# A change to a kernel

A Trainium2 kernel in raw Bass. Each change is traced through the code before it is run; then its result is given, and at the end why.

## The inputs

From the reference program:

~~~python
kernel_name = 'mk_seq_postln_d2_jaxref_r8_168c80'
~~~

The reference program's inputs, by name, type and shape:

~~~text
L0_attn_x: float32 [4, 512, 256]
L0_attn_wq: float32 [256, 256]
L0_attn_wk: float32 [256, 64]
L0_attn_wv: float32 [256, 64]
L0_attn_wo: float32 [256, 256]
L0_ffn_gate_w: float32 [256, 8]
L0_ffn_w1: float32 [8, 256, 128]
L0_ffn_b1: float32 [8, 128]
L0_ffn_w2: float32 [8, 128, 256]
L0_ffn_b2: float32 [8, 256]
L0_ffn_shared_w1: float32 [256, 256]
L0_ffn_shared_b1: float32 [256]
L0_ffn_shared_w2: float32 [256, 256]
L0_ffn_shared_b2: float32 [256]
L1_attn_Wq: float32 [256, 1536]
L1_attn_Wk: float32 [256, 1536]
L1_attn_Wv: float32 [256, 384]
L1_attn_Wb: float32 [256, 12]
L1_attn_Wa: float32 [256, 12]
L1_attn_Wg: float32 [256, 384]
L1_attn_Wo: float32 [384, 256]
L1_attn_conv_wq: float32 [1536, 4]
L1_attn_conv_wk: float32 [1536, 4]
L1_attn_conv_wv: float32 [384, 4]
L1_attn_A_log: float32 [12]
L1_attn_dt_bias: float32 [12]
L1_attn_norm_w: float32 [32]
L1_ffn_gate_w: float32 [16, 256]
L1_ffn_w_gate: float32 [16, 256, 176]
L1_ffn_w_up: float32 [16, 256, 176]
L1_ffn_w_down: float32 [16, 176, 256]
L1_ffn_sw_gate: float32 [256, 352]
L1_ffn_sw_up: float32 [256, 352]
L1_ffn_sw_down: float32 [352, 256]
~~~

## The kernel

This version passes the check below. Parts that the changes do not touch are left out, as marked.

~~~python
import numpy as np
from contextlib import ExitStack
import concourse.bass as bass
from concourse import mybir
F32 = mybir.dt.float32
BF16 = mybir.dt.bfloat16
ALU = mybir.AluOpType
ACT = mybir.ActivationFunctionType
AX = mybir.AxisListType
P = 128
BATCH, T, C = 4, 512, 256
NT = T // P
TILES = BATCH * NT
CK = C // P
EPS_LN = 1e-5
A_HEADS, A_KV, A_D, WINDOW = 16, 4, 16, 32
A_ROT = A_HEADS + A_KV
# ... lines 18 to 22 left out
NEG = -1.0e30
# ... lines 24 to 31 left out
    inv = (np.float32(1.0) / np.float32(10000.0) ** (np.arange(0, A_D, 2, dtype=np.float32) / np.float32(A_D))).astype(np.float32)
# ... lines 33 to 37 left out
    later = (w >= q // WINDOW * WINDOW) & (w <= q)
    first = np.where(q < WINDOW, w <= q, (w >= q // WINDOW * WINDOW - HALF) & (w <= q - HALF))
    later, first = (np.where(m, 0.0, NEG) for m in (later, first))
# ... lines 41 to 49 left out
def layer0_attention(nc, d):
    ctx, sems = ExitStack(), []
    with ctx:
        def sb(name, shape, dt=F32):
            return ctx.enter_context(nc.sbuf_tensor("a_" + name, shape, dt))
        def pb(name, shape, dt=F32):
            return ctx.enter_context(nc.psum_tensor("a_" + name, shape, dt))
        def sem(name):
            sems.append(nc.alloc_semaphore("a_" + name))
            return sems[-1]
        ident, identb = sb("ident", [P, P]), sb("identb", [P, P], BF16)
# ... lines 61 to 77 left out
        inv_z, scaled = sb("inv_z", [P, 2, NT, 4]), sb("scaled", [P, 2, NT, 4, A_D])
# ... lines 79 to 81 left out
        rstd, mhalf = sb("rstd", [P, NT]), sb("mhalf", [P, NT])
        TB = [pb(f"turn{n}", [P, T]) for n in range(2)]
        AB = [pb(f"acc{n}", [P, 2, T]) for n in range(2)]
        CB = [pb(f"out{n}", [P, T]) for n in range(2)]
        TBh = [t[:].bitcast(BF16) for t in TB]
        loaded, x_in, x_turned, xT_ready = sem("loaded"), sem("x_in"), sem("x_turned"), sem("xT_ready")
        projected, split, chain, v_copied = sem("projected"), sem("split"), sem("chain"), sem("v_copied")
# ... lines 89 to 94 left out
        var_ready, rstd_ready, ln_done, stored, ones = sem("var_ready"), sem("rstd_ready"), sem("ln_done"), sem("stored"), sem("ones")
# ... lines 96 to 179 left out
                def weigh(h):
                    pe.wait_ge(expd, 2 * A_HEADS * b + 2 * h + 2)
                    if h % 4 == 0 and h:
                        pe.wait_ge(ot_ready, 2 * A_KV * b + h // 2)
                    p0, p1 = probs[:, h % 2, 0, :], probs[:, h % 2, 1, :]
                    past = [p1[:, 0:T], p1[:, T:T + 384], p0[:, T:T + 256], p0[:, T + 256:T + 384]]
                    rows = slice(32 * (h % 4), 32 * (h % 4) + 32)
                    for j in range(NT):
                        nc.tensor.matmul(CB[0][rows, j * P:T], v_tile[:, j, h // 4, :], past[j], start=j == 0, stop=j == NT - 1)
                    for i in range(NT):
                        last = nc.tensor.matmul(CB[1][rows, i * P:(i + 1) * P], v_win[:, i, h // 4, :], p0[:, i * P:(i + 1) * P],
                                                start=True, stop=True)
                    last.then_inc(pv_done, 1)
# ... lines 193 to 396 left out
def layer0_experts(nc, d):
    ctx, sems = ExitStack(), []
    with ctx:
        def sb(name, shape, dt=F32):
            return ctx.enter_context(nc.sbuf_tensor("f_" + name, shape, dt))
        def pb(name, shape, dt=F32):
            return ctx.enter_context(nc.psum_tensor("f_" + name, shape, dt))
        def sem(name):
            sems.append(nc.alloc_semaphore("f_" + name))
            return sems[-1]
        ident = sb("ident", [P, P])
# ... lines 408 to 419 left out
        rstd, mhalf = sb("rstd", [P, NT]), sb("mhalf", [P, NT])
        TB = [pb(f"turn{n}", [P, T]) for n in range(2)]
        HB = [pb(f"hid{n}", [P, T]) for n in range(2)]
        YB = [pb(f"sum{n}", [P, NT, C]) for n in range(2)]
        loaded, x_in, x_turned, xT_ready, consts = sem("loaded"), sem("x_in"), sem("x_turned"), sem("xT_ready"), sem("consts")
        routed, shifted, exped, gated, g_turned, gT_ready = (sem(n) for n in ("routed", "shifted", "exped", "gated", "g_turned", "gT_ready"))
        hidden, gelued, summed, added, chain = (sem(n) for n in ("hidden", "gelued", "summed", "added", "chain"))
        var_ready, rstd_ready, ln_done, stored = (sem(n) for n in ("var_ready", "rstd_ready", "ln_done", "stored"))
# ... lines 428 to 470 left out
                def project(u):
                    chunks = range(F_SH) if u == 0 else [u + F_SH - 1]
                    pe.wait_ge(gelued, F_UNITS * b + chunks[-1] + 1)
                    pe.wait_ge(added, F_SUMS * b + max(u - 1, 0))
                    for t in range(NT):
                        for n in chunks:
                            last = nc.tensor.matmul(YB[u % 2][:, t, :], h[:, n % 4, t * P:(t + 1) * P], w2[:, n, :],
                                                    start=n == chunks[0], stop=u > 0)
                        if u == 0:
                            last = nc.tensor.matmul(YB[0][:, t, :], gatesT[:, t * P:(t + 1) * P], b2[:], start=False, stop=True)
                    last.then_inc(summed, 1)
# ... lines 482 to 580 left out
D_H, D_K, D_V, TAPS = 12, 128, 32, 4
KDIM, VDIM = D_H * D_K, D_H * D_V
VC = VDIM // P
CH = NT
EPS_L2, EPS_RMS = 1e-6, 1e-5
BLK = 16
NB = P // BLK
H = P // 2
# ... lines 589 to 598 left out
def layer1_projections(nc, d):
    ctx, sems = ExitStack(), []
    with ctx:
        def sb(name, shape, dt=F32):
            return ctx.enter_context(nc.sbuf_tensor("p_" + name, shape, dt))
        def pb(name, shape, dt=F32):
            return ctx.enter_context(nc.psum_tensor("p_" + name, shape, dt))
        def sem(name):
            sems.append(nc.alloc_semaphore("p_" + name))
            return sems[-1]
        NG = VDIM + 2 * D_H
        ident = sb("ident", [P, P])
        upto, after, ones = sb("upto", [P, P]), sb("after", [P, P]), sb("ones", [P, P])
        w = sb("w", [P, CK, NG])
        x, xT, hT = sb("x", [P, NT, C]), sb("xT", [P, CK, T]), sb("hT", [P, CK, TILES * P])
# ... lines 614 to 616 left out
        beta, g = sb("beta", [P, D_H, TILES]), sb("g", [P, D_H, TILES])
# ... lines 618 to 620 left out
        conv, vT, v_tok = sb("conv", [P, 2, T]), sb("vT", [P, BATCH, T]), sb("v_tok", [P, TILES, P])
        TB = [pb(f"turn{n}", [P, T]) for n in range(2)]
        GB = [pb(f"gate{n}", [P, T]) for n in range(2)]
        VB = [pb(f"val{n}", [P, T]) for n in range(2)]
        loaded, x_in, x_turned, xT_ready, projected, silued, copied, gated, stored = (
            sem(n) for n in ("loaded", "x_in", "x_turned", "xT_ready", "projected", "silued", "copied", "gated", "stored"))
        chain, achain, summed, decayed, out = (sem(n) for n in ("chain", "achain", "summed", "decayed", "out"))
        w_in, v_proj, v_scaled, v_conv, v_silu, v_turned, v_out, v_stored, hT_ready = (
            sem(n) for n in ("w_in", "v_proj", "v_scaled", "v_conv", "v_silu", "v_turned", "v_out", "v_stored", "hT_ready"))
# ... lines 630 to 702 left out
        def _(act):
# ... lines 704 to 712 left out
            with act.Fori(0, VC) as m:
                act.wait_ge(w_in, 32 * m + 32)
                def silu(b):
                    act.wait_ge(v_conv, BATCH * m + b + 1)
                    nc.scalar.activation(vT[:, b, :], conv[:, b % 2, :], ACT.Silu).then_inc(v_silu, 1)
# ... lines 718 to 746 left out
        def _(dve):
# ... lines 748 to 759 left out
            with dve.Fori(0, VC) as m:
                dve.wait_ge(v_stored, 16 * m)
                for b in range(BATCH):
                    dve.wait_ge(v_scaled, BATCH * m + b + 1)
                    for j in range(1, TAPS):
                        dst = conv[:, b % 2, j:T]
# ... lines 766 to 791 left out
            for n in range(SERIES - 1, 0, -1):
                link(nc.vector.scalar_tensor_tensor(z[:], z[:], 1.0 / (2 * n + 1), q[:], ALU.add, ALU.mult))
            link(nc.vector.scalar_tensor_tensor(z[:], z[:], 1.0, s[:], ALU.add, ALU.mult))
            link(nc.vector.scalar_tensor_tensor(z[:], z[:], 2.0, acc[:], ALU.mult, ALU.add))
            link(nc.vector.tensor_scalar(z[:], z[:], -1.0, None, ALU.mult))
# ... lines 797 to 802 stand in the diff
        def sb(name, shape, dt=F32):
            return ctx.enter_context(nc.sbuf_tensor("d_" + name, shape, dt))
        def pb(name, shape, dt=F32):
            return ctx.enter_context(nc.psum_tensor("d_" + name, shape, dt))
        def sem(name):
            sems.append(nc.alloc_semaphore("d_" + name))
            return sems[-1]
        ident, identb = sb("ident", [P, P]), sb("identb", [P, P], BF16)
        upto, after, ones1 = sb("upto", [P, P]), sb("after", [P, P]), sb("ones1", [P, 1])
        past, pair = sb("past", [P, CH, P], BF16), sb("pair", [P, P])
        hT = sb("hT", [P, CK, TILES * P])
        decays = sb("decays", [P, 3, D_H, TILES])
        beta, g = sb("beta", [P, D_H, TILES]), sb("g", [P, D_H, TILES])
# ... lines 816 to 824 stand in the diff
        g_upto = sb("g_upto", [P, 2, CH, P])
        decay = sb("decay", [P, 2, CH, P])
        AT, qkT = sb("AT", [P, 2, TILES, P]), sb("qkT", [P, 2, TILES, P])
        blk, prod = sb("blk", [P, BLK, BLK]), sb("prod", [P, BLK, BLK])
# ... lines 829 to 855 stand in the diff
        v_d, gate_d, o_d = (d[n].rearrange("(t p) (h c) -> h p t c", p=P, c=D_V) for n in ("v", "gate", "o"))
        a_blk, u_blk, l_blk = d["a_blk"], d["u_blk"], d["l_blk"]
# ... lines 858 to 876 stand in the diff
            for dst, src in ((ident[:], d["c_ident"]), (identb[:], d["c_identb"]), (upto[:], d["c_upto"]), (after[:], d["c_after"]),
# ... lines 878 to 914 stand in the diff
                sp.wait_ge(inv_out, 32 * n + 32)
                for j in range(NB):
# ... lines 917 to 991 stand in the diff
                for b in range(BATCH):
                    pe.wait_ge(x1_e, BATCH * n + b + 1)
                    times(b, U16, X1).then_inc(u1, 1)
                for b in range(BATCH):
                    pe.wait_ge(u1_e, 2 * BATCH * n + b + 1)
                    times(b, X1, U16).then_inc(u1, 1)
# ... lines 998 to 1000 left out
                for b in range(BATCH):
                    pe.wait_ge(x2_e, BATCH * n + b + 1)
                    times(b, U, X2).then_inc(u2, 1)
                for b in range(BATCH):
                    pe.wait_ge(u2_e, 2 * BATCH * n + b + 1)
                    times(b, X2, U).then_inc(u2, 1)
                for b in range(BATCH):
# ... lines 1008 to 1014 stand in the diff
                    pe.sem_inc(carrier)
                    for c in range(CH):
# ... lines 1017 to 1034 stand in the diff
                            last = nc.tensor.matmul(LB[3][:, b, 0:D_V], k_tok[:, b * CH + c, :], eps[:, b, :], start=True, stop=True)
                        last.then_inc(added, 1)
# ... lines 1037 to 1069 stand in the diff
                        ins.then_inc(done, 1)
                q = [slice(32 * j, 32 * (j + 1)) for j in range(4)]
                lo, hi = slice(0, H), slice(H, P)
                rows = [slice(b * CH, (b + 1) * CH) for b in range(BATCH)]
# ... lines 1074 to 1080 left out
                for b in range(BATCH):
                    act.wait_ge(u2, 2 * BATCH * n + BATCH + b + 1)
                    cut(U[:, rows[b], :], LB[b], q[0], q[1])
                    cut(U[:, rows[b], :], LB[b], q[2], q[3], u2_e)
                for b in range(BATCH):
                    act.wait_ge(x3, BATCH * n + b + 1)
                    cut(X3[:, rows[b], :], LB[b], hi, lo, x3_e, sign=-1.0)
# ... lines 1088 to 1175 stand in the diff
                    left = blk[:, r, None, r + 1:BLK].broadcast_to([P, m, m])
                    right = inv[:, r + 1:BLK, r + 1:BLK].rearrange("p t c -> p c t")
                    nc.vector.tensor_tensor(prod[:, 0:m, 0:m], left, right, ALU.mult).then_inc(bchain, 1)
                    dve.wait_ge(bchain, (2 * BLK - 3) * n + 2 * m - 1)
                    ins = nc.vector.tensor_reduce(inv[:, r, r + 1:BLK], prod[:, 0:m, 0:m], AX.X, ALU.add, negate=True)
                    if r:
                        ins.then_inc(bchain, 1)
                        dve.wait_ge(bchain, (2 * BLK - 3) * n + 2 * m)
# ... lines 1184 to 1190 stand in the diff
                    dec = decays[:, 1, n, b * CH:(b + 1) * CH]
                    nc.vector.tensor_tensor(k_tok[:, rows[b], :], LB[b][:], dec[:, :, None].broadcast_to([P, CH, P]), ALU.mult).then_inc(k_ready, 1)
                for b in range(BATCH):
                    dve.wait_ge(x1, BATCH * n + b + 1)
                    nc.vector.tensor_tensor(X1[:, rows[b], :], LB[b][:], pair[:, None, :].broadcast_to([P, CH, P]), ALU.mult).then_inc(x1_e, 1)
                for b in range(BATCH):
                    dve.wait_ge(u1, 2 * BATCH * n + b + 1)
                    nc.vector.tensor_tensor(L[:, rows[b], :], LB[b][:], L16[:, rows[b], :], ALU.add).then_inc(u1_e, 1)
# ... lines 1199 to 1221 stand in the diff
                            dve.wait_ge(s_dec, (CH - 2) * n + c)
                            nc.vector.tensor_tensor(S[:], LB[3][:, :, 0:D_V], S_decayed[:], ALU.add).then_inc(s_ready, 1)
                        else:
                            nc.vector.tensor_copy(S[:], LB[3][:, :, 0:D_V]).then_inc(s_ready, 1)
                        dve.wait_ge(added, (2 * CH - 1) * n + 2 * c + 2)
                    else:
                        dve.wait_ge(added, (2 * CH - 1) * n + 2 * c + 1)
                    if c:
# ... lines 1230 to 1251 stand in the diff
M_C = -(-M_I // P)
M_CS = -(-M_IS // P)
SLOT = 6
# ... lines 1255 to 1269 left out
def layer1_output(nc, d):
    ctx, sems = ExitStack(), []
    with ctx:
        def sb(name, shape, dt=F32):
            return ctx.enter_context(nc.sbuf_tensor("m_" + name, shape, dt))
        def pb(name, shape, dt=F32):
            return ctx.enter_context(nc.psum_tensor("m_" + name, shape, dt))
        def sem(name):
            sems.append(nc.alloc_semaphore("m_" + name))
            return sems[-1]
        ident, before, ones = sb("ident", [P, P]), sb("before", [P, P], BF16), sb("ones", [P, P], BF16)
# ... lines 1281 to 1286 left out
        y, x3, x3T = sb("y", [P, NT, C]), sb("x3", [P, NT, C]), sb("x3T", [P, CK, T])
# ... lines 1288 to 1290 left out
        rstd, mhalf = sb("rstd", [P, NT]), sb("mhalf", [P, NT])
# ... lines 1292 to 1308 left out
        TB = [pb(f"turn{n}", [P, T]) for n in range(2)]
        GB = [pb(f"hid{n}", [P, T]) for n in range(4)]
# ... lines 1311 to 1323 left out
        w_in = [sem(f"e_w_in{s}") for s in range(2)]
# ... lines 1325 to 1332 left out
        def later(n, least=1):
            return not isinstance(n, int) or n >= least
# ... lines 1335 to 1379 left out
        def _(pe):
            pe.wait_ge(loaded, LOADED)
            pe.wait_ge(consts, 8)
            def project(b):
# ... lines 1384 to 1387 left out
                for k in range(VC):
                    bank = (TB[0], TB[1], GB[0])[k]
# ... lines 1390 to 1481 left out
            def project(b):
                act.wait_ge(o_turned, b + 1)
                for k in range(VC):
                    nc.scalar.activation(oT[:, k, :], (TB[0], TB[1], GB[0])[k][:], ACT.Copy).then_inc(oT_ready, 1)
# ... lines 1486 to 1746 left out
~~~

## The check

Each version is built for the chip and then run in the instruction-level simulator with its race detector on. The run must end, and the outputs must be finite and agree with the reference within bounds. A version can fail by a data race, a semaphore race, a deadlock, NaN or inf, wrong values, a read of memory that it has not written, or a refusal by the build. The simulator fills memory that was never written with NaN and refuses most reads of bytes that still belong to an earlier tile. The race detector takes semaphore waits and drains, with what follows from them, as order. Queue order serves between TensorE's matmuls and transposes, except in the row-tile case below; on another engine it does not order a compute instruction's write after an earlier compute instruction's read, whatever the distance. It also counts as data races, when nothing orders them, two engines on one PSUM bank and 32-partition quadrant, reads included; two matmuls from different row tiles of one tiling mode into one bank and quadrant; and two Pool instructions in which different Q7 cores both read or both write the same 16 partitions, the cores being counted from each operand's start partition. A wait on an engine's compute instruction covers its earlier compute instructions. Most reads of SBUF or PSUM bytes last written under another tensor's name are refused, padding included.

## Change 1, to the kernel above

~~~diff
--- before.py
+++ after.py
@@ -797,6 +797,7 @@
             nc.vector.tensor_tensor(g[:], z[:], decay_rate[:, :, None].broadcast_to([P, D_H, TILES]), ALU.mult).then_inc(g_ready, 1)
     nc.clear_and_free_semaphores(sems)
     nc.all_engine_barrier()
+KQ_BUFS = 3
 def layer1_delta_rule(nc, d):
     ctx, sems = ExitStack(), []
     with ctx:
@@ -816,9 +817,9 @@
         power = sb("power", [P, 2, TILES])
         w = sb("w", [P, 2, 2, CK, P])
         cw = sb("cw", [P, 2, 2, TAPS])
-        v_h, gate_h = sb("v_h", [P, 2, TILES, D_V]), sb("gate_h", [P, 2, TILES, D_V])
+        v_h, gate_h = sb("v_h", [P, 3, TILES, D_V]), sb("gate_h", [P, 3, TILES, D_V])
         conv = sb("conv", [P, 2, T])
-        kq = sb("kq", [P, 2, 2, BATCH, T])
+        kq = sb("kq", [P, KQ_BUFS, 2, BATCH, T])
         squares = sb("squares", [P, 2, 2, T])
         norm2, norm = sb("norm2", [P, 2, TILES]), sb("norm", [P, 2, 2, TILES])
         a = sb("a", [P, 2, TILES])
@@ -829,27 +830,29 @@
         inv, invT = sb("inv", [P, BLK, BLK]), sb("invT", [P, BLK, BLK])
         U16, L16 = sb("U16", [P, TILES, P]), sb("L16", [P, TILES, P])
         U, L = sb("U", [P, TILES, P]), sb("L", [P, TILES, P])
-        X1, X2, X3 = sb("X1", [P, TILES, P]), sb("X2", [P, TILES, P]), sb("X3", [P, TILES, P])
+        X1, X2 = sb("X1", [P, TILES, P]), sb("X2", [P, TILES, P])
+        X3 = X1
         k_tok = sb("k_tok", [P, TILES, P])
         R = sb("R", [P, BATCH, D_V])
         S, S_decayed = sb("S", [P, BATCH, D_V]), sb("S_decayed", [P, BATCH, D_V])
         eps, from_S = sb("eps", [P, BATCH, D_V]), sb("from_S", [P, BATCH, D_V])
-        o, o2 = sb("o", [P, TILES, D_V]), sb("o2", [P, TILES, D_V])
+        o = sb("o", [P, TILES, D_V])
         mean2 = sb("mean2", [P, TILES])
         mhalf = sb("mhalf", [P, TILES])
         o_out = sb("o_out", [P, TILES, D_V])
+        o2 = o_out
         PB = [pb(f"prep{n}", [P, T]) for n in range(2)]
         DB, NB_ = pb("dec", [P, T]), pb("nrm", [P, 2, TILES])
         LB = [pb(f"rec{n}", [P, CH, P]) for n in range(4)]
         (loaded, consts, w_in, v_in, proj, scaled, conved, silued, squared, norms, n_ready, pow_ready, gu_ready,
          diff, decayed, kk, attn, blk_out, blk_in, inverted, inv_out, inv_back, k_turned, k_ready, x1, x1_e, u1, u1_e, x2,
-         x2_e, u2, u2_e, x3, x3_e, u3, u3_e, from_s, r_ready, solved, eps_ready, added, s_ready, o_ready, s_dec, mean_ready,
-         rms_ready, o_done, stored, chain, bchain, rchain) = (sem(n) for n in (
+         x2_e, u2, u2_e, x3, x3_e, u3, u3_e, from_k, from_q, r_ready, solved, eps_ready, added, s_ready, o_ready, s_dec, mean_ready,
+         rms_ready, o_done, stored, cchain, nchain, bchain, rchain) = (sem(n) for n in (
             "loaded", "consts", "w_in", "v_in", "proj", "scaled", "conved", "silued", "squared", "norms", "n_ready", "pow_ready",
             "gu_ready", "diff", "decayed", "kk", "attn", "blk_out", "blk_in", "inverted", "inv_out",
             "inv_back", "k_turned", "k_ready", "x1", "x1_e", "u1", "u1_e", "x2", "x2_e", "u2", "u2_e", "x3", "x3_e", "u3",
-            "u3_e", "from_s", "r_ready", "solved", "eps_ready", "added", "s_ready", "o_ready", "s_dec", "mean_ready",
-            "rms_ready", "o_done", "stored", "chain", "bchain", "rchain"))
+            "u3_e", "from_k", "from_q", "r_ready", "solved", "eps_ready", "added", "s_ready", "o_ready", "s_dec", "mean_ready",
+            "rms_ready", "o_done", "stored", "cchain", "nchain", "bchain", "rchain"))
         carrier, sp_carrier = sem("carrier"), sem("sp_carrier")
         wkq = [d["L1_attn_Wk"].rearrange("(k p) (h c) -> h p k c", p=P, c=P), d["L1_attn_Wq"].rearrange("(k p) (h c) -> h p k c", p=P, c=P)]
         cwkq = [d["L1_attn_conv_wk"].rearrange("(h p) c -> h p c", p=P), d["L1_attn_conv_wq"].rearrange("(h p) c -> h p c", p=P)]
@@ -858,19 +861,6 @@
         by_b = lambda t, c: t.rearrange("p (b c) v -> p b c v", b=BATCH)[:, :, c, :]
         def decays_of(which, n, c):
             return decays[:, which, n, :].rearrange("p (b c) -> p b c", b=BATCH)[:, :, c:c + 1].broadcast_to([P, BATCH, D_V])
-        def later(n, least=1):
-            return not isinstance(n, int) or n >= least
-        def steps(eng, names):
-            prepare, recur, invert = names
-            prepare(0, 0)
-            invert(0, 0)
-            with eng.Fori(0, D_H // 2 - 1) as i:
-                for s in range(2):
-                    prepare(2 * i + s + 1, 1 - s)
-                    recur(2 * i + s, s, True)
-            prepare(D_H - 1, 1)
-            recur(D_H - 2, 0, True)
-            recur(D_H - 1, 1, False)
         block = ctx.enter_context(nc.Block())
         @block.sync
         def _(sp):
@@ -878,37 +868,30 @@
                              (past[:], d["c_past"]), (pair[:], d["c_pair"]), (hT[:], d["hT"]), (decays[:], d["decays"]),
                              (beta[:], d["beta"]), (g[:], d["g"])):
                 sp.dma_start(dst, src).then_inc(loaded, 16)
-            def load_weights(n, s):
-                if later(n, 2):
+            def load_weights(n):
+                if n >= 2:
                     sp.wait_ge(conved, 8 * n - 8)
                     sp.sem_inc(sp_carrier)
                 for i in range(2):
-                    sp.dma_start(w[:, s, i, :, :], wkq[i][n, :, :, :]).then_inc(w_in, 16)
-                    sp.dma_start(cw[:, s, i, :], cwkq[i][n, :, :]).then_inc(w_in, 16)
-            def prepare(n, s):
-                if later(n, 2):
-                    sp.wait_ge(o_done, n - 1)
+                    sp.dma_start(w[:, n % 2, i, :, :], wkq[i][n, :, :, :]).then_inc(w_in, 16)
+                    sp.dma_start(cw[:, n % 2, i, :], cwkq[i][n, :, :]).then_inc(w_in, 16)
+            def load_values(n):
+                if n >= 3:
+                    sp.wait_ge(o_done, n - 2)
                     sp.sem_inc(sp_carrier)
-                sp.dma_start(v_h[:, s, :, :], v_d[n, :, :, :]).then_inc(v_in, 16)
-                sp.dma_start(gate_h[:, s, :, :], gate_d[n, :, :, :]).then_inc(v_in, 16)
+                sp.dma_start(v_h[:, n % 3, :, :], v_d[n, :, :, :]).then_inc(v_in, 16)
+                sp.dma_start(gate_h[:, n % 3, :, :], gate_d[n, :, :, :]).then_inc(v_in, 16)
+            def spread_blocks(n):
                 sp.wait_ge(attn, 8 * n + 8)
                 for j in range(NB):
                     r = slice(BLK * j, BLK * (j + 1))
-                    sp.dma_start(a_blk[j, :, :, :].rearrange("c s t -> s c t"), AT[r, s, :, r]).then_inc(blk_out, 16)
+                    sp.dma_start(a_blk[j, :, :, :].rearrange("c s t -> s c t"), AT[r, n % 2, :, r]).then_inc(blk_out, 16)
                 sp.wait_ge(blk_out, 16 * NB * (n + 1))
                 sp.sem_inc(sp_carrier)
-                if later(n):
+                if n:
                     sp.wait_ge(inverted, 2 * n)
                 sp.dma_start(blk[:].rearrange("p s t -> p (s t)"), a_blk.rearrange("j c s t -> (j c) (s t)")).then_inc(blk_in, 16)
-                if not isinstance(n, int) or n < D_H - 1:
-                    load_weights(n + 1, 1 - s)
-            def recur(n, s, follow):
-                if follow:
-                    invert(n + 1, 1 - s)
-                sp.wait_ge(o_done, n + 1)
-                sp.sem_inc(sp_carrier)
-                sp.dma_start(o_d[n, :, :, :], o_out[:]).then_inc(stored, 16)
-            def invert(n, s):
+            def gather_blocks(n):
                 sp.wait_ge(inverted, 2 * n + 2)
                 sp.dma_start(u_blk.rearrange("j c s t -> (j c) (s t)"), inv[:].rearrange("p s t -> p (s t)")).then_inc(inv_out, 16)
                 sp.dma_start(l_blk.rearrange("j c s t -> (j c) (s t)"), invT[:].rearrange("p s t -> p (s t)")).then_inc(inv_out, 16)
@@ -917,75 +900,89 @@
                     r = slice(BLK * j, BLK * (j + 1))
                     sp.dma_start(U16[r, :, r], u_blk[j, :, :, :].rearrange("c s t -> s c t")).then_inc(inv_back, 16)
                     sp.dma_start(L16[r, :, r], l_blk[j, :, :, :].rearrange("c s t -> s c t")).then_inc(inv_back, 16)
-            load_weights(0, 0)
-            steps(sp, (prepare, recur, invert))
+            def store(n):
+                sp.wait_ge(o_done, n + 1)
+                sp.sem_inc(sp_carrier)
+                sp.dma_start(o_d[n, :, :, :], o_out[:]).then_inc(stored, 16)
+            load_weights(0)
+            load_weights(1)
+            for n in range(3):
+                load_values(n)
+            spread_blocks(0)
+            gather_blocks(0)
+            load_weights(2)
+            spread_blocks(1)
+            for n in range(D_H):
+                if n + 3 < D_H:
+                    load_weights(n + 3)
+                if n + 1 < D_H:
+                    gather_blocks(n + 1)
+                store(n)
+                if n + 3 < D_H:
+                    load_values(n + 3)
+                if n + 2 < D_H:
+                    spread_blocks(n + 2)
             sp.wait_ge(stored, 16 * D_H)
         @block.tensor
         def _(pe):
             pe.wait_ge(loaded, 160)
-            pe.wait_ge(consts, 9)
-            def prepare(n, s):
-                pe.wait_ge(w_in, 64 * n + 64)
-                def sum_squares(b):
-                    if b == 0 and later(n):
-                        pe.wait_ge(n_ready, n)
-                    pe.wait_ge(squared, BATCH * n + b + 1)
-                    for i in range(2):
-                        for c in range(CH):
-                            last = nc.tensor.matmul(NB_[:, i, b * CH + c:b * CH + c + 1], squares[:, b % 2, i, c * P:(c + 1) * P], ones1[:],
-                                                    start=True, stop=True)
-                    last.then_inc(norms, 1)
+            pe.wait_ge(consts, 8)
+            def project(n, f):
+                b, i = f // 2, f % 2
+                if f == 0:
+                    pe.wait_ge(w_in, 64 * n + 64)
+                if f >= 2:
+                    pe.wait_ge(conved, 8 * n + f - 1)
+                elif n:
+                    pe.wait_ge(attn, 8 * n)
+                for k in range(CK):
+                    last = nc.tensor.matmul(PB[f % 2][:], w[:, n % 2, i, k, :], hT[:, k, b * T:(b + 1) * T], start=k == 0, stop=k == CK - 1)
+                last.then_inc(proj, 1)
+            def sum_squares(n, b):
+                if b == 0 and n:
+                    pe.wait_ge(n_ready, n)
+                pe.wait_ge(squared, BATCH * n + b + 1)
+                for i in range(2):
+                    for c in range(CH):
+                        last = nc.tensor.matmul(NB_[:, i, b * CH + c:b * CH + c + 1], squares[:, b % 2, i, c * P:(c + 1) * P], ones1[:],
+                                                start=True, stop=True)
+                last.then_inc(norms, 1)
+            def form(n):
+                sum_squares(n, 2)
+                sum_squares(n, 3)
                 for f in range(8):
-                    b, i = f // 2, f % 2
-                    if f >= 2:
-                        pe.wait_ge(conved, 8 * n + f - 1)
-                    elif later(n):
-                        pe.wait_ge(attn, 8 * n)
-                    for k in range(CK):
-                        last = nc.tensor.matmul(PB[f % 2][:], w[:, s, i, k, :], hT[:, k, b * T:(b + 1) * T], start=k == 0, stop=k == CK - 1)
-                    last.then_inc(proj, 1)
-                    if f in (5, 7):
-                        sum_squares(f // 2 - 2)
-                def differences(b):
-                    pe.wait_ge(gu_ready, BATCH * n + b + 1)
-                    if b or later(n):
-                        pe.wait_ge(decayed, BATCH * n + b)
-                    nc.tensor.matmul(DB[:], after[:], g_upto[:, b % 2, :, :].rearrange("p c t -> p (c t)"), start=True, stop=False)
-                    nc.tensor.matmul(DB[:], identb[:], past[:].rearrange("p c t -> p (c t)"), start=False, stop=True).then_inc(diff, 1)
-                def products(f):
                     b, c2 = f // 2, f % 2
+                    if c2 == 0:
+                        pe.wait_ge(gu_ready, BATCH * n + b + 1)
+                        if b or n:
+                            pe.wait_ge(decayed, BATCH * n + b)
+                        if b == 0 and 2 <= n:
+                            pe.wait_ge(o_ready, CH * (n - 1))
+                        nc.tensor.matmul(DB[:], after[:], g_upto[:, b % 2, :, :].rearrange("p c t -> p (c t)"), start=True, stop=False)
+                        nc.tensor.matmul(DB[:], identb[:], past[:].rearrange("p c t -> p (c t)"), start=False, stop=True).then_inc(diff, 1)
                     if f < 2:
                         pe.wait_ge(conved, 8 * n + 8)
-                        pe.wait_ge(silued, 8 * n + 2)
+                        pe.wait_ge(silued, 8 * n + 8)
                     else:
                         pe.wait_ge(attn, 8 * n + f - 1)
                     for c in range(2):
                         t0 = (2 * c2 + c) * P
-                        last = nc.tensor.matmul(PB[f % 2][:, 2 * c * P:2 * (c + 1) * P], kq[:, s, 0, b, t0:t0 + P], kq[:, s, :, b, t0:t0 + P],
-                                                start=True, stop=True)
+                        last = nc.tensor.matmul(PB[f % 2][:, 2 * c * P:2 * (c + 1) * P], kq[:, n % KQ_BUFS, 0, b, t0:t0 + P],
+                                                kq[:, n % KQ_BUFS, :, b, t0:t0 + P], start=True, stop=True)
                     last.then_inc(kk, 1)
-                differences(0)
-                products(0)
-                products(1)
-                sum_squares(2)
-                sum_squares(3)
-                for b in range(1, BATCH):
-                    differences(b)
-                    products(2 * b)
-                    products(2 * b + 1)
-            def recur(n, s, follow):
-                if later(n):
+            def times(b, left, right):
+                for c in range(CH):
+                    last = nc.tensor.matmul(LB[b][:, c, :], left[:, b * CH + c, :], right[:, b * CH + c, :], start=True, stop=True)
+                return last
+            def invert(n):
+                if n:
                     pe.wait_ge(o_ready, CH * n)
                 for b in range(BATCH):
                     for c in range(CH):
-                        last = nc.tensor.transpose(LB[b][:, c, :], kq[:, s, 0, b, c * P:(c + 1) * P], ident[:])
+                        last = nc.tensor.transpose(LB[b][:, c, :], kq[:, n % KQ_BUFS, 0, b, c * P:(c + 1) * P], ident[:])
                     last.then_inc(k_turned, 1)
                 pe.wait_ge(inv_back, 16 * 2 * NB * (n + 1))
-                def times(b, left, right):
-                    for c in range(CH):
-                        last = nc.tensor.matmul(LB[b][:, c, :], left[:, b * CH + c, :], right[:, b * CH + c, :], start=True, stop=True)
-                    return last
-                A = AT[:, s, :, :]
+                A = AT[:, n % 2, :, :]
                 for b in range(BATCH):
                     pe.wait_ge(k_ready, BATCH * n + b + 1)
                     times(b, A, L16).then_inc(x1, 1)
@@ -1008,7 +1005,7 @@
                     pe.wait_ge(u2_e, 2 * BATCH * n + BATCH + b + 1)
                     pe.sem_inc(carrier)
                     for c in range(CH):
-                        last = nc.tensor.matmul(LB[b][H:P, c, 0:H], AT[0:H, s, b * CH + c, H:P], L[0:H, b * CH + c, 0:H], start=True, stop=True)
+                        last = nc.tensor.matmul(LB[b][H:P, c, 0:H], AT[0:H, n % 2, b * CH + c, H:P], L[0:H, b * CH + c, 0:H], start=True, stop=True)
                     last.then_inc(x3, 1)
                 for b in range(BATCH):
                     pe.wait_ge(x3_e, BATCH * n + b + 1)
@@ -1017,18 +1014,29 @@
                         last = nc.tensor.matmul(LB[b][0:H, c, H:P], X3[H:P, b * CH + c, 0:H], U[H:P, b * CH + c, H:P], start=True, stop=True)
                     last.then_inc(u3, 1)
                 pe.wait_ge(u3_e, BATCH * (n + 1))
+            def recur(n):
+                ahead = n + 2 < D_H
                 for c in range(CH):
                     if c:
                         pe.wait_ge(s_ready, (CH - 1) * n + c)
                         for b in range(BATCH):
-                            for i in range(2):
-                                last = nc.tensor.matmul(LB[0][:, b, i * D_V:(i + 1) * D_V], kq[:, s, i, b, c * P:(c + 1) * P], S[:, b, :],
-                                                        start=True, stop=True)
-                        last.then_inc(from_s, 1)
+                            last = nc.tensor.matmul(LB[0][:, b, 0:D_V], kq[:, n % KQ_BUFS, 0, b, c * P:(c + 1) * P], S[:, b, :], start=True, stop=True)
+                        last.then_inc(from_k, 1)
+                        if c == 1:
+                            pe.wait_ge(decayed, BATCH * min(n + 2, D_H))
+                        for b in range(BATCH):
+                            last = nc.tensor.matmul(DB[:, b * P:b * P + D_V], kq[:, n % KQ_BUFS, 1, b, c * P:(c + 1) * P], S[:, b, :], start=True, stop=True)
+                        last.then_inc(from_q, 1)
+                    if ahead:
+                        project(n + 2, 2 * c)
                     pe.wait_ge(r_ready, CH * n + c + 1)
                     for b in range(BATCH):
                         last = nc.tensor.matmul(LB[1][:, b, 0:D_V], U[:, b * CH + c, :], R[:, b, :], start=True, stop=True)
                     last.then_inc(solved, 1)
+                    if ahead:
+                        project(n + 2, 2 * c + 1)
+                        if c >= 2:
+                            sum_squares(n + 2, c - 2)
                     pe.wait_ge(eps_ready, CH * n + c + 1)
                     if c < CH - 1:
                         for b in range(BATCH):
@@ -1037,33 +1045,46 @@
                     if c:
                         pe.wait_ge(o_ready, CH * n + c)
                     for b in range(BATCH):
-                        last = nc.tensor.matmul(LB[2][:, b, 0:D_V], qkT[:, s, b * CH + c, :], eps[:, b, :], start=True, stop=True)
+                        last = nc.tensor.matmul(LB[2][:, b, 0:D_V], qkT[:, n % 2, b * CH + c, :], eps[:, b, :], start=True, stop=True)
                     last.then_inc(added, 1)
-            steps(pe, (prepare, recur, lambda n, s: None))
+            for n in range(2):
+                for f in range(8):
+                    project(n, f)
+                    if f in (5, 7):
+                        sum_squares(n, f // 2 - 2)
+                form(n)
+            for n in range(D_H):
+                invert(n)
+                recur(n)
+                if n + 2 < D_H:
+                    form(n + 2)
         @block.scalar
         def _(act):
             act.wait_ge(loaded, 160)
-            act.wait_ge(consts, 9)
-            def prepare(n, s):
+            act.wait_ge(consts, 8)
+            def silu(n, f):
+                b, i = f // 2, f % 2
+                act.wait_ge(conved, 8 * n + f + 1)
+                nc.scalar.activation(kq[:, n % KQ_BUFS, i, b, :], conv[:, f % 2, :], ACT.Silu).then_inc(silued, 1)
+            def convolve(n):
                 act.wait_ge(w_in, 64 * n + 64)
-                def silu(f):
-                    b, i = f // 2, f % 2
-                    act.wait_ge(conved, 8 * n + f + 1)
-                    nc.scalar.activation(kq[:, s, i, b, :], conv[:, f % 2, :], ACT.Silu).then_inc(silued, 1)
+                if n >= KQ_BUFS:
+                    act.wait_ge(o_ready, CH * (n - 2))
                 for f in range(8):
                     act.wait_ge(proj, 8 * n + f + 1)
                     if f >= 2:
-                        silu(f - 2)
+                        silu(n, f - 2)
                         act.wait_ge(silued, 8 * n + f - 1)
-                    nc.scalar.activation(conv[:, f % 2, :], PB[f % 2][:], ACT.Copy, scale=cw[:, s, f % 2, TAPS - 1:TAPS]).then_inc(scaled, 1)
-                silu(6)
-                silu(7)
+                    nc.scalar.activation(conv[:, f % 2, :], PB[f % 2][:], ACT.Copy, scale=cw[:, n % 2, f % 2, TAPS - 1:TAPS]).then_inc(scaled, 1)
+                silu(n, 6)
+                silu(n, 7)
+            def decays_up(n):
                 for b in range(BATCH):
                     act.wait_ge(diff, BATCH * n + b + 1)
                     if b >= 2:
                         act.wait_ge(attn, 8 * n + 2 * b - 2)
                     nc.scalar.activation(decay[:, b % 2, :, :], DB[:].rearrange("p (c t) -> p c t", c=CH), ACT.Exp).then_inc(decayed, 1)
-            def recur(n, s, follow):
+            def invert(n):
                 def cut(dst, src, r, c, done=None, sign=1.0):
                     ins = nc.scalar.activation(dst[r, :, c], src[r, :, c], ACT.Copy, scale=sign)
                     if done:
@@ -1088,88 +1109,117 @@
                 for b in range(BATCH):
                     act.wait_ge(u3, BATCH * n + b + 1)
                     cut(U[:, rows[b], :], LB[b], lo, hi, u3_e)
-            steps(act, (prepare, recur, lambda n, s: None))
+            for n in range(2):
+                convolve(n)
+                decays_up(n)
+            for n in range(D_H):
+                invert(n)
+                if n + 2 < D_H:
+                    convolve(n + 2)
+                    decays_up(n + 2)
         @block.gpsimd
         def _(pool):
-            for m, value in ((U16, 0.0), (L16, 0.0), (X2, 0.0), (X3, 0.0), (inv, 0.0), (ones1, 1.0), (mhalf, -0.5)):
+            for m, value in ((U16, 0.0), (L16, 0.0), (X2, 0.0), (inv, 0.0), (ones1, 1.0), (mhalf, -0.5)):
                 nc.gpsimd.memset(m[:], value).then_inc(consts, 1)
             nc.gpsimd.memset(power[:, 0, :], 0.5)
             nc.gpsimd.memset(power[:, 1, :], -0.5).then_inc(consts, 1)
-            pool.wait_ge(consts, 8)
+            pool.wait_ge(consts, 7)
             nc.gpsimd.affine_select(out=inv[:], in_=inv[:], compare_op=ALU.not_equal, fill=1.0, base=0,
                                     pattern=[[1, BLK], [-1, BLK]], channel_multiplier=0).then_inc(consts, 1)
             pool.wait_ge(loaded, 160)
             def spread(n, b):
+                if b >= 2:
+                    pool.wait_ge(diff, BATCH * n + b - 1)
+                elif n:
+                    pool.wait_ge(diff, BATCH * n - BATCH + b + 3)
                 nc.gpsimd.tensor_tensor(g_upto[:, b % 2, :, :], upto[:, None, :].broadcast_to([P, CH, P]),
                                         g[:, n, b * CH:(b + 1) * CH, None].broadcast_to([P, CH, P]), ALU.mult).then_inc(gu_ready, 1)
-            def prepare(n, s):
-                for b in range(2):
-                    if later(n):
-                        pool.wait_ge(diff, BATCH * n - BATCH + b + 3)
-                    spread(n, b)
-                for b in range(BATCH):
-                    pool.wait_ge(silued, 8 * n + 2 * b + 2)
-                    if b >= 2:
-                        pool.wait_ge(norms, BATCH * n + b - 1)
-                    elif later(n):
-                        pool.wait_ge(norms, BATCH * n - BATCH + b + 3)
-                    src = kq[:, s, :, b, :]
-                    nc.gpsimd.tensor_tensor(squares[:, b % 2, :, :], src, src, ALU.mult).then_inc(squared, 1)
+            def square(n, b):
+                pool.wait_ge(silued, 8 * n + 2 * b + 2)
+                if b >= 2:
+                    pool.wait_ge(norms, BATCH * n + b - 1)
+                elif n:
+                    pool.wait_ge(norms, BATCH * n - BATCH + b + 3)
+                src = kq[:, n % KQ_BUFS, :, b, :]
+                nc.gpsimd.tensor_tensor(squares[:, b % 2, :, :], src, src, ALU.mult).then_inc(squared, 1)
+            def raise_norms(n):
                 pool.wait_ge(n_ready, n + 1)
-                nc.gpsimd.tensor_tensor(norm[:, s, :, :], norm2[:], power[:], ALU.pow).then_inc(pow_ready, 1)
-                for b in range(2, BATCH):
-                    pool.wait_ge(diff, BATCH * n + b - 1)
-                    spread(n, b)
-            def recur(n, s, follow):
-                for c in range(1, CH):
-                    if c < CH - 1:
-                        pool.wait_ge(s_ready, (CH - 1) * n + c)
-                        nc.gpsimd.tensor_tensor(S_decayed[:], S[:], decays_of(2, n, c), ALU.mult).then_inc(s_dec, 1)
+                nc.gpsimd.tensor_tensor(norm[:, n % 2, :, :], norm2[:], power[:], ALU.pow).then_inc(pow_ready, 1)
+            def decay_state(n, c):
+                pool.wait_ge(s_ready, (CH - 1) * n + c)
+                nc.gpsimd.tensor_tensor(S_decayed[:], S[:], decays_of(2, n, c), ALU.mult).then_inc(s_dec, 1)
+            def raise_means(n):
                 pool.wait_ge(mean_ready, n + 1)
                 nc.gpsimd.tensor_tensor(mean2[:], mean2[:], mhalf[:], ALU.pow).then_inc(rms_ready, 1)
-            steps(pool, (prepare, recur, lambda n, s: None))
+            for n in range(2):
+                spread(n, 0)
+                spread(n, 1)
+                for b in range(BATCH):
+                    square(n, b)
+                raise_norms(n)
+                spread(n, 2)
+                spread(n, 3)
+            for n in range(D_H):
+                ahead = n + 2 < D_H
+                if ahead:
+                    spread(n + 2, 0)
+                    spread(n + 2, 1)
+                decay_state(n, 1)
+                if ahead:
+                    square(n + 2, 0)
+                decay_state(n, 2)
+                if ahead:
+                    square(n + 2, 1)
+                    square(n + 2, 2)
+                    square(n + 2, 3)
+                raise_means(n)
+                if ahead:
+                    raise_norms(n + 2)
+                    spread(n + 2, 2)
+                    spread(n + 2, 3)
         @block.vector
         def _(dve):
             dve.wait_ge(loaded, 160)
-            dve.wait_ge(consts, 9)
-            def prepare(n, s):
-                for f in range(8):
-                    dve.wait_ge(scaled, 8 * n + f + 1)
-                    for j in range(1, TAPS):
-                        dst = conv[:, f % 2, j:T]
-                        ins = nc.vector.scalar_tensor_tensor(dst, PB[f % 2][:, 0:T - j], cw[:, s, f % 2, TAPS - 1 - j:TAPS - j], dst, ALU.mult, ALU.add)
-                        if j < TAPS - 1:
-                            ins.then_inc(chain, 1)
-                            dve.wait_ge(chain, 19 * n + 2 * f + j)
-                    ins.then_inc(conved, 1)
+            dve.wait_ge(consts, 8)
+            def convolve(n, f):
+                dve.wait_ge(scaled, 8 * n + f + 1)
+                for j in range(1, TAPS):
+                    dst = conv[:, f % 2, j:T]
+                    ins = nc.vector.scalar_tensor_tensor(dst, PB[f % 2][:, 0:T - j], cw[:, n % 2, f % 2, TAPS - 1 - j:TAPS - j], dst, ALU.mult, ALU.add)
+                    if j < TAPS - 1:
+                        ins.then_inc(cchain, 1)
+                        dve.wait_ge(cchain, 2 * (8 * n + f) + j)
+                ins.then_inc(conved, 1)
+            def scales(n):
                 dve.wait_ge(norms, BATCH * (n + 1))
-                if later(n):
+                if n:
                     dve.wait_ge(pow_ready, n)
                 nc.vector.tensor_scalar(norm2[:], NB_[:], EPS_L2, None, ALU.add).then_inc(n_ready, 1)
                 dve.wait_ge(n_ready, n + 1)
-                nc.vector.reciprocal(a[:, s, :], norm2[:, 0, :]).then_inc(chain, 1)
-                dve.wait_ge(chain, 19 * n + 17)
-                nc.vector.tensor_tensor(a[:, s, :], a[:, s, :], beta[:, n, :], ALU.mult).then_inc(chain, 1)
-                dve.wait_ge(chain, 19 * n + 18)
-                for f in range(8):
-                    b, c2 = f // 2, f % 2
-                    if c2 == 0:
-                        dve.wait_ge(decayed, BATCH * n + b + 1)
-                    dve.wait_ge(kk, 8 * n + f + 1)
-                    bank = PB[f % 2][:].rearrange("p (c i t) -> p c i t", c=2, i=2)
-                    for c in range(2):
-                        t = b * CH + 2 * c2 + c
-                        nc.vector.scalar_tensor_tensor(AT[:, s, t, :], bank[:, c, 0, :], a[:, s, t:t + 1], decay[:, b % 2, 2 * c2 + c, :], ALU.mult, ALU.mult)
-                    t = b * CH + 2 * c2
-                    nc.vector.tensor_tensor(qkT[:, s, t:t + 2, :], bank[:, :, 1, :], decay[:, b % 2, 2 * c2:2 * c2 + 2, :], ALU.mult).then_inc(attn, 1)
+                nc.vector.reciprocal(a[:, n % 2, :], norm2[:, 0, :]).then_inc(nchain, 1)
+                dve.wait_ge(nchain, 3 * n + 1)
+                nc.vector.tensor_tensor(a[:, n % 2, :], a[:, n % 2, :], beta[:, n, :], ALU.mult).then_inc(nchain, 1)
+                dve.wait_ge(nchain, 3 * n + 2)
+            def weigh(n, f):
+                b, c2 = f // 2, f % 2
+                if c2 == 0:
+                    dve.wait_ge(decayed, BATCH * n + b + 1)
+                dve.wait_ge(kk, 8 * n + f + 1)
+                bank = PB[f % 2][:].rearrange("p (c i t) -> p c i t", c=2, i=2)
+                for c in range(2):
+                    t = b * CH + 2 * c2 + c
+                    nc.vector.scalar_tensor_tensor(AT[:, n % 2, t, :], bank[:, c, 0, :], a[:, n % 2, t:t + 1], decay[:, b % 2, 2 * c2 + c, :], ALU.mult, ALU.mult)
+                t = b * CH + 2 * c2
+                nc.vector.tensor_tensor(qkT[:, n % 2, t:t + 2, :], bank[:, :, 1, :], decay[:, b % 2, 2 * c2:2 * c2 + 2, :], ALU.mult).then_inc(attn, 1)
+            def scale_values(n):
                 dve.wait_ge(pow_ready, n + 1)
                 dve.wait_ge(v_in, 32 * n + 32)
-                nc.vector.tensor_tensor(v_h[:, s, :, :], v_h[:, s, :, :], norm[:, s, 0, :, None].broadcast_to([P, TILES, D_V]), ALU.mult)\
-                    .then_inc(chain, 1)
-                dve.wait_ge(chain, 19 * n + 19)
+                nc.vector.tensor_tensor(v_h[:, n % 3, :, :], v_h[:, n % 3, :, :], norm[:, n % 2, 0, :, None].broadcast_to([P, TILES, D_V]), ALU.mult)\
+                    .then_inc(nchain, 1)
+                dve.wait_ge(nchain, 3 * n + 3)
             def invert_rows(n):
                 dve.wait_ge(blk_in, 16 * n + 16)
-                if later(n):
+                if n:
                     dve.wait_ge(inv_out, 32 * n)
                 for m in range(1, BLK):
                     r = BLK - 1 - m
@@ -1184,7 +1234,7 @@
                 ins.then_inc(inverted, 1)
                 dve.wait_ge(inverted, 2 * n + 1)
                 nc.vector.tensor_copy(invT[:].rearrange("p t s -> p s t"), inv[:]).then_inc(inverted, 1)
-            def recur(n, s, follow):
+            def evacuate(n):
                 rows = [slice(b * CH, (b + 1) * CH) for b in range(BATCH)]
                 for b in range(BATCH):
                     dve.wait_ge(k_turned, BATCH * n + b + 1)
@@ -1199,23 +1249,28 @@
                 for b in range(BATCH):
                     dve.wait_ge(u1, 2 * BATCH * n + BATCH + b + 1)
                     nc.vector.tensor_tensor(U[:, rows[b], :], LB[b][:], U16[:, rows[b], :], ALU.add).then_inc(u1_e, 1)
-                base = 7 * n
-                if follow:
-                    invert_rows(n + 1)
+            def recur(n):
+                ahead = n + 2 < D_H
+                base = 3 * n + 4 * n
                 for c in range(CH):
-                    r_src = by_b(v_h[:, s, :, :], c)
+                    r_src = by_b(v_h[:, n % 3, :, :], c)
                     if c:
-                        dve.wait_ge(o_ready, CH * n + c)
-                        dve.wait_ge(from_s, (CH - 1) * n + c)
-                        nc.vector.tensor_tensor(from_S[:], LB[0][:, :, D_V:2 * D_V], decays_of(0, n, c), ALU.mult)
+                        dve.wait_ge(from_k, (CH - 1) * n + c)
                         nc.vector.tensor_tensor(R[:], LB[0][:, :, 0:D_V], decays_of(0, n, c), ALU.mult).then_inc(rchain, 1)
                         dve.wait_ge(rchain, base + c)
                         nc.vector.tensor_tensor(R[:], r_src, R[:], ALU.subtract).then_inc(r_ready, 1)
+                        dve.wait_ge(o_ready, CH * n + c)
+                        dve.wait_ge(from_q, (CH - 1) * n + c)
+                        nc.vector.tensor_tensor(from_S[:], DB[:].rearrange("p (b t) -> p b t", b=BATCH)[:, :, 0:D_V], decays_of(0, n, c), ALU.mult)
+                        if ahead:
+                            convolve(n + 2, 2 * c - 1)
                     else:
                         nc.vector.tensor_copy(R[:], r_src).then_inc(r_ready, 1)
                     dve.wait_ge(solved, CH * n + c + 1)
-                    nc.vector.tensor_tensor(eps[:], LB[1][:, :, 0:D_V], a[:, s, :].rearrange("p (b c) -> p b c", b=BATCH)[:, :, c:c + 1]
+                    nc.vector.tensor_tensor(eps[:], LB[1][:, :, 0:D_V], a[:, n % 2, :].rearrange("p (b c) -> p b c", b=BATCH)[:, :, c:c + 1]
                                             .broadcast_to([P, BATCH, D_V]), ALU.mult).then_inc(eps_ready, 1)
+                    if ahead:
+                        convolve(n + 2, 2 * c)
                     if c < CH - 1:
                         dve.wait_ge(added, (2 * CH - 1) * n + 2 * c + 1)
                         if c:
@@ -1230,22 +1285,47 @@
                         nc.vector.tensor_tensor(by_b(o[:], c), LB[2][:, :, 0:D_V], from_S[:], ALU.add).then_inc(o_ready, 1)
                     else:
                         nc.vector.tensor_copy(by_b(o[:], c), LB[2][:, :, 0:D_V]).then_inc(o_ready, 1)
+                if ahead:
+                    convolve(n + 2, 7)
                 dve.wait_ge(o_ready, CH * n + CH)
                 vec = lambda t: t[:, :, None].broadcast_to([P, TILES, D_V])
-                nc.vector.tensor_tensor(o[:], o[:], vec(norm[:, s, 1, :]), ALU.mult).then_inc(rchain, 1)
+                nc.vector.tensor_tensor(o[:], o[:], vec(norm[:, n % 2, 1, :]), ALU.mult).then_inc(rchain, 1)
                 dve.wait_ge(rchain, base + 4)
+                if n:
+                    dve.wait_ge(stored, 16 * n)
                 nc.vector.tensor_tensor(o2[:], o[:], o[:], ALU.mult).then_inc(rchain, 1)
                 dve.wait_ge(rchain, base + 5)
                 nc.vector.tensor_reduce(mean2[:], o2[:], AX.X, ALU.add).then_inc(rchain, 1)
                 dve.wait_ge(rchain, base + 6)
                 nc.vector.tensor_scalar(mean2[:], mean2[:], 1.0 / D_V, EPS_RMS, ALU.mult, ALU.add).then_inc(mean_ready, 1)
-                nc.vector.tensor_tensor(o[:], o[:], gate_h[:, s, :, :], ALU.mult).then_inc(rchain, 1)
+                nc.vector.tensor_tensor(o[:], o[:], gate_h[:, n % 3, :, :], ALU.mult).then_inc(rchain, 1)
                 dve.wait_ge(rchain, base + 7)
+            def finish(n):
                 dve.wait_ge(rms_ready, n + 1)
-                if later(n):
-                    dve.wait_ge(stored, 16 * n)
-                nc.vector.tensor_tensor(o_out[:], o[:], vec(mean2), ALU.mult).then_inc(o_done, 1)
-            steps(dve, (prepare, recur, lambda n, s: invert_rows(n)))
+                nc.vector.tensor_tensor(o_out[:], o[:], mean2[:, :, None].broadcast_to([P, TILES, D_V]), ALU.mult).then_inc(o_done, 1)
+            for n in range(2):
+                for f in range(8):
+                    convolve(n, f)
+                scales(n)
+                for f in range(8):
+                    weigh(n, f)
+                scale_values(n)
+                if n == 0:
+                    invert_rows(0)
+            for n in range(D_H):
+                evacuate(n)
+                if n + 1 < D_H:
+                    invert_rows(n + 1)
+                recur(n)
+                if n + 2 < D_H:
+                    scales(n + 2)
+                    for f in range(8):
+                        weigh(n + 2, f)
+                        if f == 3:
+                            finish(n)
+                    scale_values(n + 2)
+                else:
+                    finish(n)
     nc.clear_and_free_semaphores(sems)
     nc.all_engine_barrier()
 M_E, M_TOP, M_I, M_IS, CAP = 16, 4, 176, 352, 128
~~~

### Trace

1. Hunks in order.
- `KQ_BUFS = 3`; `v_h`, `gate_h` go from 2 to 3 slots and `kq` from 2 to 3; `X3 = X1`; `o2 = o_out`.
- `from_s` splits into `from_k`/`from_q`, and `chain` into `cchain`/`nchain`.
- `steps`/`Fori` become unrolled Python loops that prepare two heads ahead.
- SP: `load_weights(0)`, `load_weights(1)`, three `load_values`, then spreads and gathers.
- PE: `project`, `sum_squares`, `form`, `invert`, `recur`; the q product moves into `DB`.
- ACT: `convolve`, `decays_up`, `invert`. Pool: one memset fewer, `squares` interleaved with `decay_state`.
- DVE: `convolve`, `scales`, `weigh`, `scale_values`, `evacuate`, `recur`, `finish`.

2. Does SBUF still fit? Bytes per partition: constants up to `pair` 3332; `hT` 16384; `decays` 2304; `beta`, `g` 1536; `power` 128; `w` 4096; `cw` 64; `v_h`+`gate_h` 12288; `conv` 4096; `kq` 3*2*4*512*4 = 49152; `squares` 8192; `norm2`, `norm`, `a` 512; `g_upto`+`decay` 8192; `AT`+`qkT` 32768; `blk`, `prod`, `inv`, `invT` 4096; `U16`, `L16`, `U`, `L`, `X1`, `X2` 49152; `k_tok` 8192; `R`, `S`, `S_decayed`, `eps`, `from_S` 2560; `o` 2048; `mean2`, `mhalf` 128; `o_out` 2048. The sum is 211268. The limit is about 212,800, so about 1.5 KB remains. It fits, barring large padding. PSUM stays at 2+1+1+4 = 8 banks.

3. Does `X3 = X1` collide? PE's last X1 read is `times(b, X1, U16).then_inc(u1, 1)`. ACT writes X3 after `act.wait_ge(x3, ...)`, and x3 comes from a later PE instruction. The read is `X3[H:P, b * CH + c, 0:H]`, exactly the block that `cut(..., hi, lo, ...)` writes, so the dropped memset is not needed. The next head's X1 write waits for `x1`, after the u3 matmuls. Closed. Pool constants are 6 + 1 + 1 = 8, matching `consts, 8`; the inner wait of 7 also matches.

4. Does `o2 = o_out` collide? DVE waits `stored, 16 * n` before the square, and store(n-1) precedes it on SP. The reduce's read is closed by `rchain, base + 6` before `finish` overwrites it. `finish(n)` reads `o`; before `recur(n+1)` writes `o`, DVE waits on nchain in `scale_values`, or for n = 10 on `x1`, which follows `k_ready`. Closed.

5. DB shared by decay differences and the q product: head n at c = 1 waits `decayed, BATCH * min(n + 2, D_H)`, so head n+1's Exp reads are over (n=0: 8; n=10 and 11: 48). `form(n+2)` waits `o_ready, CH * (n + 1)`, past the last `from_S` read. For c = 2, 3, `s_ready` is incremented after DVE's earlier `from_S` read. `from_S` is read back after waiting `added`, which follows PE's wait on `eps_ready`, a later DVE instruction. Closed.

6. `kq` slot n%3: ACT's `convolve(3)` waits `o_ready, 4`, all of head 0. `kq[2]` is fresh for head 2. For n = 11 the wait is 36, heads 0 to 8. Closed. `AT`, `a` and `norm` slot n%2 are rewritten in `scales`/`weigh(n+2)` after `recur(n)`, whose chain waits cover the reads. `cchain` is 2*(8n+f)+j, two per convolve; `nchain` is three per head. Both counts agree.

7. Deadlock in the interleave? At c = 1, PE `project(n+2, 2)` needs conved for f = 0, which DVE runs at c = 0 after `eps`. `project(n+2, 3)` needs f = 1, which DVE runs before waiting `solved`. Pool's `square(n+2, 0)` needs silu 1, released by proj f = 3 at c = 1, before `decay_state(n, 2)` is needed. At c = 3, `sum_squares(n+2, 1)` needs silu 3, released by proj f = 5. SP: `gather_blocks(n+1)` needs inverted, whose `blk_in` came from spread_blocks(n+1) one trip earlier. `store(n)` needs `finish(n)`, which comes after `weigh(n+2, 3)` and needs nothing later from SP. No cycle.

8. Which DMAs share `w_in`? In the old code SP issued `load_weights(0, 0)` and the next set only after `sp.wait_ge(attn, 8 * n + 8)`. Attn 8 follows PE's `w_in, 64`, so all 64 had arrived before head 1's DMAs were issued. Now SP runs:
`load_weights(0)`
`load_weights(1)`
The guard `if n >= 2: sp.wait_ge(conved, 8 * n - 8)` applies to neither. Eight DMAs, 128 increments in all, are in flight on one semaphore. PE and ACT both do `wait_ge(w_in, 64 * n + 64)`, 64 for head 0.

9. Is 64 tied to head 0's four DMAs by anything? All eight come from the same queue. The Trainium skill (DMA: Bandwidth & Descriptors) says completion is not FIFO per issuing engine, and that with two DMAs in flight on one semaphore a wait for the first one's total can be filled by the second one's early engine completions. Thus part of `w[:, 1]`'s increments can meet the 64 while `w[:, 0]` or `cw[:, 0]` is still landing. Nothing else stands between SP's DMA and PE's read of `w[:, 0, i, k, :]`. `loaded, 160` concerns ten other DMAs and is a full total. This one does not close: a wait that different increments can meet, and an unordered read behind it.

10. `v_in` has the same shape. `for n in range(3): load_values(n)` issues six DMAs, 96 increments, with no wait. DVE waits `v_in, 32` for head 0, then 64 for head 1. Previously head 1's values were issued after `inverted` 2, which DVE reaches only past `v_in, 32`. That order is gone. It is a second instance of the same fault.

11. Later trips: `load_weights(3)` waits conved 16 and follows `attn` 16. `blk_out`, `inv_out` and `inv_back` are waited at full outstanding totals, with the next batch held by consumer progress. `stored` is likewise bounded, by `o_done`. Those close.

12. Weighing: space, aliases, DB sharing and the interleave hold up. The first fault met is `w_in` 64 at head 0, at the very start of this layer, with no ordering on any schedule; `v_in` 32 comes next. Values would probably be right when completions happen to arrive in order, so the expected finding is the race detector's report on the semaphore wait. A report as a data race on `w` is the alternative. A detector that orders DMAs of one queue would let the version pass.

Verdict before the run: it fails with a semaphore race (chance of passing: 14 in 100).

### Result

The version failed with a semaphore race.

~~~text
SemaphoreRace: Activation (I-8122) waits for semaphore $102 d_w_in >= 64, which can be met by SP (I-3078) (incremented it to 16), SP (I-3079) (incremented it to 32), SP (I-3080) (incremented it to 48), SP (I-3081) (incremented it to 64) and also by SP (I-3082) (incremented it to 80), SP (I-3083) (incremented it to 96), SP (I-3084) (incremented it to 112), SP (I-3085) (incremented it to 128): on hardware the wait may pass after either.
~~~

## Trying a fix

Steps 8 and 9 found this: Activation's wait for `d_w_in` 64 is ACT's head 0 wait; SP I-3078 to I-3081 are `load_weights(0)`, I-3082 to I-3085 `load_weights(1)`. Step 10 names `v_in`. Each slot needs its own semaphore.

~~~diff
--- before.py
+++ after.py
@@ -845,9 +845,9 @@
         DB, NB_ = pb("dec", [P, T]), pb("nrm", [P, 2, TILES])
         LB = [pb(f"rec{n}", [P, CH, P]) for n in range(4)]
-        (loaded, consts, w_in, v_in, proj, scaled, conved, silued, squared, norms, n_ready, pow_ready, gu_ready,
+        (loaded, consts, proj, scaled, conved, silued, squared, norms, n_ready, pow_ready, gu_ready,
          diff, decayed, kk, attn, blk_out, blk_in, inverted, inv_out, inv_back, k_turned, k_ready, x1, x1_e, u1, u1_e, x2,
          x2_e, u2, u2_e, x3, x3_e, u3, u3_e, from_k, from_q, r_ready, solved, eps_ready, added, s_ready, o_ready, s_dec, mean_ready,
          rms_ready, o_done, stored, cchain, nchain, bchain, rchain) = (sem(n) for n in (
-            "loaded", "consts", "w_in", "v_in", "proj", "scaled", "conved", "silued", "squared", "norms", "n_ready", "pow_ready",
+            "loaded", "consts", "proj", "scaled", "conved", "silued", "squared", "norms", "n_ready", "pow_ready",
             "gu_ready", "diff", "decayed", "kk", "attn", "blk_out", "blk_in", "inverted", "inv_out",
             "inv_back", "k_turned", "k_ready", "x1", "x1_e", "u1", "u1_e", "x2", "x2_e", "u2", "u2_e", "x3", "x3_e", "u3",
@@ -855,4 +855,6 @@
             "rms_ready", "o_done", "stored", "cchain", "nchain", "bchain", "rchain"))
         carrier, sp_carrier = sem("carrier"), sem("sp_carrier")
+        w_in = [sem(f"w_in{s}") for s in range(2)]
+        v_in = [sem(f"v_in{s}") for s in range(3)]
         wkq = [d["L1_attn_Wk"].rearrange("(k p) (h c) -> h p k c", p=P, c=P), d["L1_attn_Wq"].rearrange("(k p) (h c) -> h p k c", p=P, c=P)]
         cwkq = [d["L1_attn_conv_wk"].rearrange("(h p) c -> h p c", p=P), d["L1_attn_conv_wq"].rearrange("(h p) c -> h p c", p=P)]
@@ -874,12 +876,12 @@
                     sp.sem_inc(sp_carrier)
                 for i in range(2):
-                    sp.dma_start(w[:, n % 2, i, :, :], wkq[i][n, :, :, :]).then_inc(w_in, 16)
-                    sp.dma_start(cw[:, n % 2, i, :], cwkq[i][n, :, :]).then_inc(w_in, 16)
+                    sp.dma_start(w[:, n % 2, i, :, :], wkq[i][n, :, :, :]).then_inc(w_in[n % 2], 16)
+                    sp.dma_start(cw[:, n % 2, i, :], cwkq[i][n, :, :]).then_inc(w_in[n % 2], 16)
             def load_values(n):
                 if n >= 3:
                     sp.wait_ge(o_done, n - 2)
                     sp.sem_inc(sp_carrier)
-                sp.dma_start(v_h[:, n % 3, :, :], v_d[n, :, :, :]).then_inc(v_in, 16)
-                sp.dma_start(gate_h[:, n % 3, :, :], gate_d[n, :, :, :]).then_inc(v_in, 16)
+                sp.dma_start(v_h[:, n % 3, :, :], v_d[n, :, :, :]).then_inc(v_in[n % 3], 16)
+                sp.dma_start(gate_h[:, n % 3, :, :], gate_d[n, :, :, :]).then_inc(v_in[n % 3], 16)
             def spread_blocks(n):
                 sp.wait_ge(attn, 8 * n + 8)
@@ -931,5 +933,5 @@
                 b, i = f // 2, f % 2
                 if f == 0:
-                    pe.wait_ge(w_in, 64 * n + 64)
+                    pe.wait_ge(w_in[n % 2], 64 * (n // 2) + 64)
                 if f >= 2:
                     pe.wait_ge(conved, 8 * n + f - 1)
@@ -1068,5 +1070,5 @@
                 nc.scalar.activation(kq[:, n % KQ_BUFS, i, b, :], conv[:, f % 2, :], ACT.Silu).then_inc(silued, 1)
             def convolve(n):
-                act.wait_ge(w_in, 64 * n + 64)
+                act.wait_ge(w_in[n % 2], 64 * (n // 2) + 64)
                 if n >= KQ_BUFS:
                     act.wait_ge(o_ready, CH * (n - 2))
@@ -1214,5 +1216,5 @@
             def scale_values(n):
                 dve.wait_ge(pow_ready, n + 1)
-                dve.wait_ge(v_in, 32 * n + 32)
+                dve.wait_ge(v_in[n % 3], 32 * (n // 3) + 32)
                 nc.vector.tensor_tensor(v_h[:, n % 3, :, :], v_h[:, n % 3, :, :], norm[:, n % 2, 0, :, None].broadcast_to([P, TILES, D_V]), ALU.mult)\
                     .then_inc(nchain, 1)
~~~

Head n's weights reuse a semaphore only after `conved` 8n - 8, which follows both waits of head n - 2. Values reuse one after `o_done` n - 2, past DVE's wait for head n - 3. Each wait is then the full outstanding total. Three more semaphores should fit. The remaining risk is a race the first report hid, in the `DB` sharing or the long interleave; the rechecked chains there close. Chance of passing: 84 in 100.

The patched version passed the check.

The pass confirms that per-slot semaphores remove the reported race and that no second fault was behind it in this check; the patched version was not run on a chip. The patch cures the fault and keeps both loads ahead, all three value slots and the rest of the change. It adds no wait. The `v_in` hunks passed with the others and were not tested alone. The printed lines show no other place to mend.

## Why change 1 failed

The rule comes from the message and from the Trainium skill (DMA: Bandwidth & Descriptors): DMAs in flight together on one semaphore can fill each other's count. Before the change SP's `attn` wait kept head 1's weights behind the `w_in` waits of PE and ACT. The race is real on a chip: `w[:, 0]` or `cw[:, 0]` can be read while still landing. The skill records stale reads of this kind on trn2.

The trace in hindsight. Steps 8 and 9 decided it, and both hold. The message confirms the semaphore, the threshold and the ACT wait. It does not name PE's wait, which has the same value.

Step 6 errs on one writer: `norm[:, n % 2]` is rewritten by Pool's `raise_norms(n + 2)`, not in `scales` or `weigh`. Pool first waits for `n_ready` n + 3, which DVE raises in `scales(n + 2)` after `recur(n)` has read the slot, so the conclusion of that step stands.

Recounted: SBUF total 211268 bytes, constants 8, `cchain` two per convolve, `nchain` three per head, `decayed` limits 8 and 48, `o_ready` 4 and 36.

Step 10's `v_in` fault follows from the code, but no run shows it. The patched version does not have it, since each slot now has its own semaphore. It keeps the aliases, the `DB` sharing and the interleave, so its pass settles those doubts and the space doubt for this check only. No deciding step rested on left-out lines.

To carry over. When a change issues loads further ahead, check for each DMA semaphore whether the next batch's increments are ordered after the consumer's wait for the previous batch, or after the increments which that wait counts. If neither holds, giving each slot in flight its own semaphore and its own per-slot count keeps the loads ahead and closes the race, provided that each reuse of a slot's semaphore is ordered in one of these two ways.
